# A change to a kernel

A Trainium2 kernel in raw Bass for eight cores. Each change is traced through the code before it is run; then its result is given, and at the end why.

## The inputs

From the reference program:

~~~python
kernel_name = 'mk_prb_d1_jaxref_1024_815be3'
def setup_inputs(seed: int = 0):
    np.random.seed(seed)
    _w = jnp.asarray
    def _L0_attn_setup():
        import jax, jax.numpy as jnp
        import numpy as np
        NUM_HEADS = 16
        EPS = 1e-06
        def _split_heads(t, h):
            b, s, d = t.shape
            return t.reshape(b, s, h, d // h).transpose(0, 2, 1, 3)
        key = jax.random.key(seed)
        ks = jax.random.split(key, 6)
        b, s, d = (4, 4096, 1024)
        scale = 1.0 / np.sqrt(d)
        return {'x': jax.random.normal(ks[0], (b, s, d), dtype=jnp.float32), 'wq': jax.random.normal(ks[1], (d, d), dtype=jnp.float32) * scale, 'wk': jax.random.normal(ks[2], (d, d), dtype=jnp.float32) * scale, 'wv': jax.random.normal(ks[3], (d, d), dtype=jnp.float32) * scale, 'wo': jax.random.normal(ks[4], (d, d), dtype=jnp.float32) * scale, 'bo': jnp.zeros((d,), dtype=jnp.float32)}
    _L0_attn_in = _L0_attn_setup()
    def _L0_ffn_setup():
        import jax, jax.numpy as jnp
        import numpy as np
        DIM = 1024
        def _reference_tuple_inner(x, W_r, W_k, W_v, mu_r, mu_k):
            B, T, C = x.shape
            x_prev = jnp.concatenate([jnp.zeros((B, 1, C), x.dtype), x[:, :-1, :]], axis=1)
            xr = mu_r * x + (1.0 - mu_r) * x_prev
            xk = mu_k * x + (1.0 - mu_k) * x_prev
            r = jax.nn.sigmoid(jnp.einsum('btc,dc->btd', xr, W_r))
            k = jnp.einsum('btc,dc->btd', xk, W_k)
            k_act = jnp.square(jax.nn.relu(k))
            out = r * jnp.einsum('btc,dc->btd', k_act, W_v)
            new_state = x[:, -1, :]
            return (out, new_state)
        key = jax.random.key(seed)
        ks = jax.random.split(key, 6)
        B, T, C = (8, 2048, DIM)
        x = jax.random.normal(ks[0], (B, T, C), dtype=jnp.float32)
        s = 1.0 / np.sqrt(C)
        W_r = jax.random.uniform(ks[1], (C, C), jnp.float32, -s, s)
        W_k = jax.random.uniform(ks[2], (C, C), jnp.float32, -s, s)
        W_v = jax.random.uniform(ks[3], (C, C), jnp.float32, -s, s)
        mu_r = jax.random.uniform(ks[4], (C,), jnp.float32)
        mu_k = jax.random.uniform(ks[5], (C,), jnp.float32)
        return {'x': x, 'W_r': W_r, 'W_k': W_k, 'W_v': W_v, 'mu_r': mu_r, 'mu_k': mu_k}
    _L0_ffn_in = _L0_ffn_setup()
    _d = {
        "L0_attn_x": _L0_attn_in["x"],
        "L0_attn_wq": _L0_attn_in["wq"],
        "L0_attn_wk": _L0_attn_in["wk"],
        "L0_attn_wv": _L0_attn_in["wv"],
        "L0_attn_wo": _L0_attn_in["wo"],
        "L0_attn_bo": _L0_attn_in["bo"],
        "L0_ffn_W_r": _L0_ffn_in["W_r"],
        "L0_ffn_W_k": _L0_ffn_in["W_k"],
        "L0_ffn_W_v": _L0_ffn_in["W_v"],
        "L0_ffn_mu_r": _L0_ffn_in["mu_r"],
        "L0_ffn_mu_k": _L0_ffn_in["mu_k"],
    }
    _x0 = _d["L0_attn_x"]
    _d["L0_attn_x"] = jax.random.normal(jax.random.fold_in(jax.random.key(seed), 1), (16, 4096, 1024), dtype=_x0.dtype)
    del _x0
    return _d
~~~

## The kernel

This version passes the check below. Parts that the changes do not touch are left out, as marked.

~~~python
import numpy as np
import ml_dtypes
import concourse.bass as bass
import concourse.mybir as mybir
from concourse.bass_utils import run_bass_kernel_spmd
F32 = mybir.dt.float32
BF16 = mybir.dt.bfloat16
AF = mybir.ActivationFunctionType
ALU = mybir.AluOpType
WNAMES = ["wq", "wk", "wv", "wo", "wr", "wkf", "wvf"]
P2W = ["wq", "wkf", "wo", "wr", "wvf"]
SEM_NAMES = [
    "d_id", "d_mu", "d_bo", "d_rw0", "d_rw1", "d_rb0", "d_rb1", "d_w0", "d_w1", "d_w2", "d_w3", "d_w4",
    "d_w5", "d_w6", "d_w7", "d_wt", "d_x0", "d_x1", "d_x2", "d_x3", "d_xw0", "d_xw1", "d_xw2", "d_t",
    "d_xn0", "d_xn1", "d_xn2", "d_xn3",
    "d_xf0", "d_xf1", "d_r0", "d_r1", "d_r2", "d_y0", "d_y1", "d_y2", "d_yl",
    "pe_t", "pe_k", "pe_v", "pe_kv",
    "pe_kvt", "pe_p", "pe_q", "pe_den", "pe_kf", "pe_r", "pe_vf", "pe_at",
    "dv_wc", "dv_mean", "dv_tmp", "dv_nv", "dv_nmr", "dv_xn", "dv_xt",
    "dv_kmin", "dv_kf", "dv_ext", "dv_pad", "dv_mr", "dv_mk", "dv_kvt", "dv_p",
    "dv_qmin", "dv_qf", "dv_eps", "dv_rc", "dv_rec", "dv_qn", "dv_u", "dv_w", "dv_y",
    "ac_wc", "ac_sq", "ac_id", "ac_ln", "ac_rstd", "ac_kexp", "ac_v",
# ... lines 23 to 25 left out
def build(S, T):
    C, NCH, TT = 1024, 8, 512
    NT = T // TT
    NG = T // 128
    GPT = TT // 128
    NTILES = S * NT
    NGG = NTILES * GPT
    KVS = 132
    VW = 144
    nc = bass.Bass("TRN2", target_bir_lowering=False)
    x_h = nc.dram_tensor("x", [S, T, C], F32, kind="ExternalInput").ap()
    w_h = {nm: nc.dram_tensor(nm, [2, 128, NCH, 512] if nm in ("wk", "wv") else [128, NCH, C],
                              F32, kind="ExternalInput").ap() for nm in WNAMES}
    bo_h = nc.dram_tensor("bo", [128, C], F32, kind="ExternalInput").ap()
    mu_h = nc.dram_tensor("mu", [128, 2 * NCH], F32, kind="ExternalInput").ap()
    ident_h = nc.dram_tensor("ident", [128, 128], BF16, kind="ExternalInput").ap()
    y_h = nc.dram_tensor("y", [S, T, C], F32, kind="ExternalOutput").ap()
    rec_h = nc.dram_tensor("rec", [2, 128, 512], BF16, kind="Internal").ap()
    xn_h = nc.dram_tensor("xn", [S, T, C], BF16, kind="Internal").ap()
    xnT_h = nc.dram_tensor("xnt", [S, 128, NCH, T], BF16, kind="Internal").ap()
    SBUF_LO, SBUF_HI = 16576, 229344
    cur = [SBUF_LO]
    def sb(name, shape, dtype, cu=cur):
        nbytes = int(np.prod(shape[1:])) * (2 if dtype == BF16 else 4)
        off = (cu[0] + 63) & ~63
        cu[0] = off + nbytes
        assert cu[0] <= SBUF_HI, (name, cu[0])
        return nc.alloc_sbuf_tensor_at(name, list(shape), dtype, offset=off).ap()
    c0 = [cur[0]]
    WT = {nm: sb("WT_" + nm, [128, NCH, 1024], BF16) for nm in P2W + ["wk", "wv"]}
    wst = [sb("wst%d" % i, [128, NCH, 512], F32, c0) for i in range(4)]
    XA = [sb("XA%d" % i, [128, NCH, 512], BF16, c0) for i in range(2)]
    PW = [WT["wk"], WT["wv"]]
    XF = [sb("XF%d" % i, [128, NCH, 528], BF16) for i in range(2)]
# ... lines 60 to 79 left out
    xn_tm = [sb("xn_tm%d" % i, [128, C], BF16, c1) for i in range(3)]
# ... lines 81 to 83 left out
    x_tm = [sb("x_tm%d" % i, [128, C], F32, c1) for i in range(4)]
# ... lines 85 to 94 left out
    PS = [nc.alloc_psum_tensor("B%d" % i, [128, 512], F32).ap() for i in range(8)]
    PB = [p.bitcast(BF16) for p in PS]
    sem = {n: nc.alloc_semaphore(name=n) for n in SEM_NAMES}
    HS = [slice(0, 512), slice(512, 1024)]
    Q4 = [slice(32 * j, 32 * j + 32) for j in range(4)]
    P_DVE = (8, 10, 12, 14)
    def p_done(s, n):
        on_dve = n in P_DVE
        before = sum((m in P_DVE) == on_dve for m in range(n + 1))
        return (sem["dv_p"], len(P_DVE) * s + before) if on_dve else (
            sem["ac_p"], (16 - len(P_DVE)) * s + before)
    P_AT = (1, 2, 4, 5)
    def rows(gg):
        return gg // NG, slice(gg % NG * 128, gg % NG * 128 + 128)
    NS = 8
    def job(gg, h):
        return NS * h + gg if gg < NS else 2 * gg + h
    def slot(gg):
        return gg if gg < NS else gg % 4
    def slot_user(gg):
        return 0 if gg < NS else gg - 7 if gg < NS + 4 else gg - 3
    NR = NTILES - 4
    def xt(ti):
        r = ti % 4 if ti < NR else ti % 2
        return XF[r][:, :, 16:528] if r < 2 else XA[r - 2]
    def xt_user(ti):
        return ti - 4 if ti < NR + 2 else ti - 2
    def xw_count(gg, r):
        return sum(g % 3 == r for g in range(NS, gg + 1))
    def norm1(gg):
        m = gg + (6 if gg < 11 else 7 if gg < 14 else 8)
        return m if m < NGG else None
    def norm2(gg):
        return {10: 17, 13: 21}.get(gg)
    def tensor(pe):
        def x_transposes(gg):
            pe.wait_ge(sem["dv_xn"], gg + 1)
            if gg > 0:
                pe.wait_ge(sem["dv_xt"], gg)
            for c in range(NCH):
                cs = slice(c * 128, (c + 1) * 128)
                t = pe.transpose(PB[7][:, cs], xn_tm[gg % 3][:, cs], ident)
            t.then_inc(sem["pe_t"], 1)
        def k_half(gg, h):
            n, X = job(gg, h), xt(gg // GPT)
            ts = slice(gg % GPT * 128, gg % GPT * 128 + 128)
            if 4 <= n < 2 * NS:
                pe.wait_ge(sem["dv_kf"], n - 3)
            elif 2 * NS <= n < 2 * NS + 2:
                pe.wait_ge(sem["ac_v"], n - 3)
            elif n >= 2 * NS + 2:
                pe.wait_ge(sem["dv_kf"], n - 1)
            b = n % 4 if n < 2 * NS else h
            for c in range(NCH):
                m = pe.matmul(PS[b][:, :], X[:, c, ts], WT["wk"][:, c, HS[h]],
                              start=(c == 0), stop=(c == NCH - 1))
            m.then_inc(sem["pe_k"], 1)
        def v_half(gg, h):
            n, X = job(gg, h), xt(gg // GPT)
            ts = slice(gg % GPT * 128, gg % GPT * 128 + 128)
            if n < 4:
                pe.wait_ge(sem["dv_kf"], 2 * NS - 3 + n)
            elif n < 2 * NS:
                pe.wait_ge(sem["ac_v"], n - 3)
            else:
                pe.wait_ge(sem["ac_v"], n - 1)
            b = n % 4 if n < 2 * NS else 2 + h
            for c in range(NCH):
                m = pe.matmul(PS[b][:, :], X[:, c, ts], WT["wv"][:, c, HS[h]],
                              start=(c == 0), stop=(c == NCH - 1))
            m.then_inc(sem["pe_v"], 1)
        def kv(gg):
            g, p = gg % NG, slot(gg)
            pe.wait_ge(sem["dv_kf"], job(gg, 1) + 1)
            pe.wait_ge(sem["ac_v"], job(gg, 1) + 1)
            if gg > 0 and g == 0:
                pe.wait_ge(sem["dv_ext"], 3 * (gg // NG))
            for pr in range(NCH):
                col = pr % 3 * KVS
                m = pe.matmul(PS[4 + pr // 3][:, col:col + 129],
                              kf_tm[p][:, pr * 128:(pr + 1) * 128], v_tm[p][:, pr, 0:129],
                              start=(g == 0 and pr % 3 == 0),
                              stop=(g == NG - 1 and (pr % 3 == 2 or pr == NCH - 1)))
            m.then_inc(sem["pe_kv"], 1)
        pe.wait_ge(sem["d_id"], 16)
        x_transposes(0)
        x_transposes(1)
        def weight_half(i):
            pe.wait_ge(sem["ac_wc"], 2 * i + 2)
            pe.wait_ge(sem["dv_wc"], 2 * i + 2)
        for h in range(2):
            weight_half(h)
            for gg in range(NS):
                if h == 0:
                    pe.wait_ge(sem["dv_xt"], gg + 1)
                k_half(gg, h)
                if h == 0 and gg == 1:
                    x_transposes(2)
                    x_transposes(3)
                if h == 0 and 2 <= gg <= 5:
                    x_transposes(gg + 2)
        for h in range(2):
            weight_half(2 + h)
            for gg in range(NS):
                v_half(gg, h)
                if h == 1 and gg > 0:
                    kv(gg - 1)
        for gg in range(NS, NGG):
            if gg % GPT == 0:
                pe.wait_ge(sem["d_t"], 16 * NCH * (gg // GPT - 1))
            for h in range(2):
                k_half(gg, h)
                v_half(gg, h)
            kv(gg - 1)
        pe.wait_ge(sem["d_wt"], 16 * 2 * len(P2W))
        for ti in range(NTILES):
            s, i, q = ti // NT, ti % NT, ti % 2
            pe.wait_ge(sem["d_xf%d" % q], 16 * (ti // 2 + 1))
            for dc in range(NCH):
                if dc >= 4:
                    pe.wait_ge(sem["dv_qf"], NCH * ti + dc - 3)
                elif ti > 0 and dc < 2:
                    pe.wait_ge(sem["ac_th"], NCH * ti - 1 + dc)
                elif ti > 0:
                    pe.wait_ge(sem["dv_u"], NCH * ti - 3 + dc)
                elif dc < 2:
                    pe.wait_ge(sem["dv_kf"], 2 * NGG - 1 + dc)
                else:
                    pe.wait_ge(sem["ac_v"], 2 * NGG - 3 + dc)
                for c in range(NCH):
                    m = pe.matmul(PS[dc % 4][:, :], WT["wq"][:, c, dc * 128:(dc + 1) * 128],
                                  XF[q][:, c, 16:528], start=(c == 0), stop=(c == NCH - 1))
                m.then_inc(sem["pe_q"], 1)
                if ti == 0 and dc == 0:
                    kv(NGG - 1)
                if i == 0 and dc == 4:
                    pe.wait_ge(sem["dv_ext"], 3 * (s + 1))
                    if ti == 0:
                        pe.wait_ge(sem["dv_xt"], NS)
                    else:
                        pe.wait_ge(sem["dv_qn"], NCH * ti)
                    for c in range(NCH):
                        t = pe.transpose(PB[7][:, c * 128:(c + 1) * 128], kvblk[s][:, c, :],
                                         ident)
                    t.then_inc(sem["pe_kvt"], 1)
            pe.wait_ge(sem["dv_mk"], NCH * (ti + 1))
            for dc in range(NCH):
                if dc >= 2:
                    pe.wait_ge(sem["ac_rl"], NCH * ti + dc - 1)
                elif ti > 0:
                    pe.wait_ge(sem["dv_w"], NCH * ti - 1 + dc)
                else:
                    pe.wait_ge(sem["dv_ext"], 3 * S)
                for c in range(NCH):
                    m = pe.matmul(PS[4 + dc % 2][:, :], WT["wkf"][:, c, dc * 128:(dc + 1) * 128],
                                  xk[:, c, :], start=(c == 0), stop=(c == NCH - 1))
                m.then_inc(sem["pe_kf"], 1)
# ... lines 252 to 259 left out
                if i == 0 and dc in P_AT:
                    for n in range(4 * P_AT.index(dc), 4 * P_AT.index(dc) + 4):
# ... lines 262 to 267 left out
                        pe.matmul(PS[n % 4][:, :], kvT[:, d, :], WT["wo"][:, d, HS[h]],
                                  start=True, stop=True).then_inc(sem["pe_p"], 1)
            def gate(hi):
                par = hi % 2
# ... lines 272 to 319 left out
    def vector(dve):
        def w_cast(i):
            dve.wait_ge(sem["d_w%d" % i], 16)
            cs = slice(4 * (i % 2) + 2, 4 * (i % 2) + 4)
            dve.tensor_copy(WT["wk" if i < 4 else "wv"][:, cs, HS[i // 2 % 2]],
                            wst[i // 2][:, cs, :]).then_inc(sem["dv_wc"], 1)
        def stats(gg):
            p = gg % 2
            dve.wait_ge(sem["ac_id"], gg + 1)
            dve.tensor_scalar(st["mean"][p], st["xsum"][p], 1.0 / C, None,
                              ALU.mult).then_inc(sem["dv_mean"], 1)
            dve.tensor_scalar(st["tmp"][p], st["sumsq"][p], -1.0 / C, None,
                              ALU.mult).then_inc(sem["dv_tmp"], 1)
            if gg >= 2:
                dve.wait_ge(sem["ac_ln"], gg - 1)
            dve.wait_ge(sem["dv_mean"], gg + 1)
            dve.wait_ge(sem["dv_tmp"], gg + 1)
            dve.scalar_tensor_tensor(st["negvar"][p], st["mean"][p], st["mean"][p],
                                     st["tmp"][p], ALU.mult, ALU.add).then_inc(sem["dv_nv"], 1)
        def apply(gg):
            p = gg % 2
            dve.wait_ge(sem["ac_rstd"], gg + 1)
            dve.tensor_scalar(st["nmr"][p], st["mean"][p], st["rstd"][p], -1.0,
                              ALU.mult, ALU.mult).then_inc(sem["dv_nmr"], 1)
            if gg >= NS + 3:
                dve.wait_ge(sem["d_xw%d" % (gg % 3)], 16 * xw_count(gg - 3, gg % 3))
            elif gg >= 3:
                dve.wait_ge(sem["pe_t"], gg - 2)
            dve.wait_ge(sem["dv_nmr"], gg + 1)
            dve.tensor_scalar(xn_tm[gg % 3], x_tm[gg % 4], st["rstd"][p], st["nmr"][p],
                              ALU.mult, ALU.add).then_inc(sem["dv_xn"], 1)
        def x_evacuate(gg):
            col = 128 * (gg % GPT)
            dve.wait_ge(sem["pe_t"], gg + 1)
            dve.tensor_copy(xt(gg // GPT)[:, :, col:col + 128],
                            PB[7][:, :]).then_inc(sem["dv_xt"], 1)
        def k_min(gg, h):
            n = job(gg, h)
            dve.wait_ge(sem["pe_k"], n + 1)
            if n >= 2:
                dve.wait_ge(sem["ac_kexp"], n - 1)
            b = n % 4 if n < 2 * NS else h
            dve.tensor_scalar(aT[n % 2], PS[b][:, :], 0.0, None, ALU.min).then_inc(sem["dv_kmin"], 1)
        def k_feature(gg, h):
            n = job(gg, h)
            dve.wait_ge(sem["ac_kexp"], n + 1)
            if gg >= NS:
                dve.wait_ge(sem["pe_kv"], slot_user(gg))
            b = n % 4 if n < 2 * NS else h
            dve.scalar_tensor_tensor(kf_tm[slot(gg)][:, HS[h]], PS[b][:, :], 0.0, eT[n % 2],
                                     ALU.max, ALU.add).then_inc(sem["dv_kf"], 1)
        def extract(s, b):
            if b == 0:
                dve.wait_ge(sem["pe_kv"], (s + 1) * NG)
            n = (3, 3, 2)[b]
            kvp = PS[4 + b][:, 0:n * KVS].rearrange("p (n w) -> p n w", w=KVS)
            pr, c0 = slice(3 * b, 3 * b + n), 34 * 3 * b
            dve.tensor_copy(kvblk[s][0:64, pr, 0:64], kvp[0:64, :, 0:64])
            dve.tensor_copy(kvblk[s][64:128, pr, 64:128], kvp[64:128, :, 64:128])
            dve.tensor_copy(km[s][0:64, c0:c0 + 34 * n - 33:34], kvp[0:64, :, 128])
            dve.tensor_copy(km[s][64:128, c0 + 1:c0 + 34 * n - 32:34],
                            kvp[64:128, :, 128]).then_inc(sem["dv_ext"], 1)
        def pad(tj):
            if tj % NT == 0:
                if tj >= 2:
                    dve.wait_ge(sem["pe_q"], NCH * (tj - 1))
                dve.memset(XF[tj % 2][:, :, 0:16], 0.0).then_inc(sem["dv_pad"], 1)
        def mix_first(lo, hi):
            for n in range(lo, hi):
                if n % 2 == 0:
                    mix_r(0, n // 2, PROD0[n // 2 % 2][0])
                else:
                    mix_k(0, n // 2, PROD0[n // 2 % 2][1])
        def mix_r(tj, c, prod):
            n = NCH * tj + c
            if c == 0:
                dve.wait_ge(sem["d_xf%d" % (tj % 2)], 16 * (tj // 2 + 1))
                dve.wait_ge(sem["dv_pad"], tj // NT + 1)
                if tj >= 2:
                    dve.wait_ge(sem["pe_r"], NCH * (tj - 1))
            dve.wait_ge(sem["ac_ar"], n + 1)
            dve.scalar_tensor_tensor(xr[tj % 2][:, c, :], XF[tj % 2][:, c, 15:527],
                                     omu[:, c:c + 1], prod, ALU.mult,
                                     ALU.add).then_inc(sem["dv_mr"], 1)
        def mix_k(tj, c, prod):
            n = NCH * tj + c
            if c == 0 and tj >= 1:
                dve.wait_ge(sem["pe_kf"], NCH * tj)
            dve.wait_ge(sem["ac_ak"], n + 1)
            dve.scalar_tensor_tensor(xk[:, c, :], XF[tj % 2][:, c, 15:527],
                                     omu[:, NCH + c:NCH + c + 1], prod, ALU.mult,
                                     ALU.add).then_inc(sem["dv_mk"], 1)
# ... lines 412 to 414 left out
        stats(1)
        x_evacuate(0)
        apply(1)
        w_cast(0)
        w_cast(1)
        x_evacuate(1)
        stats(2)
        k_min(0, 0)
# ... lines 423 to 425 left out
        apply(3)
        x_evacuate(2)
        for gg in range(1, NS):
            k_min(gg, 0)
            if gg + 3 < NS:
                stats(gg + 3)
            if gg + 2 < NS:
                x_evacuate(gg + 2)
            k_feature(gg, 0)
            if gg + 3 < NS:
# ... lines 436 to 440 left out
        for gg in range(NS):
            k_min(gg, 1)
            k_feature(gg, 1)
            if gg in (1, 2, 5, 7):
                w_cast({1: 4, 2: 5, 5: 6, 7: 7}[gg])
        stats(NS)
        for gg in range(NS, NS + 6):
            if gg + 1 < NS + 6:
                stats(gg + 1)
            apply(gg)
        dve.wait_ge(sem["d_mu"], 16)
        dve.tensor_scalar(omu, mu, -1.0, 1.0, ALU.mult, ALU.add)
        for gg in range(NS, NGG):
            if gg > NS:
                k_feature(gg - 1, 1)
                if norm2(gg - 1):
                    apply(norm2(gg - 1))
            if norm1(gg):
                stats(norm1(gg))
            if gg > NG and gg % NG == 1:
                extract(gg // NG - 1, 0)
            if gg == NGG - 2:
# ... lines 463 to 465 left out
            k_min(gg, 0)
            if gg > NG and gg % NG == 1:
                extract(gg // NG - 1, 1)
            if gg == NGG - 3:
                pad(0)
            if gg == NGG - 2:
                mix_first(3, 4)
            if gg == NGG - 1:
                mix_first(9, 10)
            k_feature(gg, 0)
            if norm1(gg):
                apply(norm1(gg))
            if gg > NG and gg % NG == 1:
                extract(gg // NG - 1, 2)
            if gg == NGG - 3:
                mix_first(0, 1)
            if gg == NGG - 2:
# ... lines 483 to 496 left out
        def q_feature(ti, dc):
            dve.wait_ge(sem["ac_qexp"], NCH * ti + dc + 1)
            if ti == 0 and dc == 0:
                dve.wait_ge(sem["pe_kv"], NGG)
            elif dc == 0:
                dve.wait_ge(sem["pe_at"], NCH * ti)
            dve.scalar_tensor_tensor(qm[:, dc, :], PS[dc % 4][:, :], 0.0, eT[dc % 2],
                                     ALU.max, ALU.add).then_inc(sem["dv_qf"], 1)
        def normalise_q(ti, dc):
            if dc % 4 == 0:
                dve.wait_ge(sem["d_rb%d" % (dc // 4)], 32 * (ti + 1))
            dve.tensor_tensor(qm[:, dc, :], qm[:, dc, :], rb[:, dc, :],
                              ALU.mult).then_inc(sem["dv_qn"], 1)
        for ti in range(NTILES):
            s, i = ti // NT, ti % NT
            for dc in range(NCH):
# ... lines 513 to 523 left out
                dve.tensor_scalar(aT[dc % 2], PS[dc % 4][:, :], 0.0, None,
                                  ALU.min).then_inc(sem["dv_qmin"], 1)
                if ti == 0 and dc == 0:
                    extract(S - 1, 0)
# ... lines 528 to 532 left out
            def p_evacuate(n):
                dve.wait_ge(sem["pe_p"], 16 * s + n + 1)
                dve.tensor_copy(PW[s][:, n // 2, HS[n % 2]],
                                PS[n % 4][:, :]).then_inc(sem["dv_p"], 1)
# ... lines 537 to 552 left out
            for hi in range(NCH * ti, NCH * (ti + 1)):
# ... lines 554 to 556 left out
                dve.scalar_tensor_tensor(th[par], th[par], 1.0, PS[2 + par][:, :],
                                         ALU.add, ALU.mult).then_inc(sem["dv_u"], 1)
                if ti + 1 < NTILES:
                    mix_r(ti + 1, c, aT[c % 2])
                    mix_k(ti + 1, c, eT[c % 2])
# ... lines 562 to 567 left out
                dve.wait_ge(sem["dv_w"], hi + 1)
                dve.tensor_tensor(xb[ga % 3][:, HS[par]], th[par], xb[ga % 3][:, HS[par]],
                                  ALU.add).then_inc(sem["dv_y"], 1)
    def scalar(act):
        def w_cast(i):
            act.wait_ge(sem["d_w%d" % i], 16)
            cs = slice(4 * (i % 2), 4 * (i % 2) + 2)
            act.activation(WT["wk" if i < 4 else "wv"][:, cs, HS[i // 2 % 2]],
                           wst[i // 2][:, cs, :], AF.Identity).then_inc(sem["ac_wc"], 1)
        def sums(gg):
            p = gg % 2
            act.wait_ge(sem["d_x%d" % (gg % 4)], 16 * (gg // 4 + 1))
            if gg >= 1:
                act.wait_ge(sem["ac_id"], gg)
            if gg >= 2:
                act.wait_ge(sem["dv_tmp"], gg - 1)
            act.activation(sq, x_tm[gg % 4], AF.Square,
                           accum_out=st["sumsq"][p]).then_inc(sem["ac_sq"], 1)
            act.wait_ge(sem["ac_sq"], gg + 1)
            act.activation(sq, x_tm[gg % 4], AF.Identity,
                           accum_out=st["xsum"][p]).then_inc(sem["ac_id"], 1)
        def rstd(gg):
            p = gg % 2
            act.wait_ge(sem["dv_nv"], gg + 1)
            if gg >= 2:
                act.wait_ge(sem["dv_xn"], gg - 1)
            act.activation(st["lnv"][p], st["negvar"][p], AF.Ln, scale=-1.0,
                           bias=epsln).then_inc(sem["ac_ln"], 1)
            act.wait_ge(sem["ac_ln"], gg + 1)
            act.activation(st["rstd"][p], st["lnv"][p], AF.Exp,
                           scale=-0.5).then_inc(sem["ac_rstd"], 1)
        def k_exp(gg, h):
            n = job(gg, h)
            act.wait_ge(sem["dv_kmin"], n + 1)
            if n >= 2:
                act.wait_ge(sem["dv_kf"], n - 1)
            act.activation(eT[n % 2], aT[n % 2], AF.Exp).then_inc(sem["ac_kexp"], 1)
        def v_evacuate(gg, h):
            n = job(gg, h)
            act.wait_ge(sem["pe_v"], n + 1)
            if gg >= NS:
                act.wait_ge(sem["pe_kv"], slot_user(gg))
            b = n % 4 if n < 2 * NS else 2 + h
            act.activation(v_tm[slot(gg)][:, 4 * h:4 * h + 4, 0:128],
                           PS[b][:, :].rearrange("p (n w) -> p n w", w=128),
                           AF.Identity).then_inc(sem["ac_v"], 1)
        def products_first(c):
            if c >= 2:
                act.wait_ge(sem["dv_mk"], c - 1)
            else:
                act.wait_ge(sem["dv_xn"], NGG - GPT + c + 1)
            products(0, c, PROD0[c % 2][0], PROD0[c % 2][1])
        def products(tj, c, pr, pk):
            if c == 0:
                act.wait_ge(sem["d_xf%d" % (tj % 2)], 16 * (tj // 2 + 1))
            act.activation(pr, XF[tj % 2][:, c, 16:528], AF.Identity,
                           scale=mu[:, c:c + 1]).then_inc(sem["ac_ar"], 1)
            act.activation(pk, XF[tj % 2][:, c, 16:528], AF.Identity,
                           scale=mu[:, NCH + c:NCH + c + 1]).then_inc(sem["ac_ak"], 1)
        act.wait_ge(sem["gp_init"], 1)
        act.activation(eT[0][:, 0:1], epsln, AF.Square)
        sums(0)
        sums(1)
        rstd(0)
        rstd(1)
        w_cast(0)
        w_cast(1)
        sums(2)
        sums(3)
        rstd(2)
        k_exp(0, 0)
        rstd(3)
        for gg in range(1, NS):
            if gg + 3 < NS:
                sums(gg + 3)
            k_exp(gg, 0)
            if gg + 3 < NS:
                rstd(gg + 3)
            if gg == 5:
                w_cast(2)
            if gg == 6:
                w_cast(3)
        for gg in range(NS):
# ... lines 651 to 653 left out
        for gg in range(NS):
            v_evacuate(gg, 0)
            if gg == 1:
                w_cast(6)
            if gg == 2:
                w_cast(7)
            if gg == 3:
                sums(8)
            if gg == 4:
                sums(9)
            if gg == 5:
                rstd(8)
            if gg == 6:
                sums(10)
                rstd(9)
        for gg in range(NS - 1):
            v_evacuate(gg, 1)
            if gg % 2 == 0:
                rstd(10 + gg // 2)
                sums(11 + gg // 2)
        for gg in range(NS, NGG):
            v_evacuate(gg - 1, 1)
            if norm1(gg) and norm1(gg) + 1 < NGG:
                sums(norm1(gg) + 1)
            if gg == NGG - 2:
                products_first(2)
# ... lines 680 to 682 left out
            if norm1(gg):
                rstd(norm1(gg))
            if gg == NGG - 2:
                products_first(3)
            v_evacuate(gg, 0)
            if norm2(gg):
                sums(norm2(gg) + 1)
            if gg == NGG - 3:
                products_first(0)
# ... lines 692 to 701 left out
        for ti in range(NTILES):
# ... lines 703 to 710 left out
            for dc in range(NCH):
# ... lines 712 to 724 left out
                if i == 0 and dc in P_AT:
                    for n in range(4 * P_AT.index(dc), 4 * P_AT.index(dc) + 4):
                        if n not in P_DVE:
                            act.wait_ge(sem["pe_p"], 16 * s + n + 1)
                            act.activation(PW[s][:, n // 2, HS[n % 2]], PS[n % 4][:, :],
                                           AF.Identity).then_inc(sem["ac_p"], 1)
            for hi in range(NCH * ti, NCH * (ti + 1)):
# ... lines 732 to 737 left out
                act.activation(th[hi % 2], PS[hi % 2][:, :], AF.Tanh,
                               scale=0.5).then_inc(sem["ac_th"], 1)
                if ti + 1 < NTILES:
                    if c >= 2:
                        act.wait_ge(sem["dv_mk"], NCH * (ti + 1) + c - 1)
# ... lines 743 to 745 left out
    def gpsimd(gp):
        gp.memset(epsln, 1e-5)
        for p in range(NS):
            gp.memset(v_tm[p][:, :, 128:129], 1.0)
        for s in range(S):
            gp.memset(km[s], 0.0)
            m = gp.memset(kvblk[s], 0.0)
        m.then_inc(sem["gp_init"], 1)
        gp.wait_ge(sem["ac_wc"], 8)
        gp.wait_ge(sem["dv_wc"], 8)
        for j, nm in enumerate(P2W):
            for h in range(2):
                gp.wait_ge(sem["pe_k"], 2 * (9 + 4 * (2 * j + h)))
                if j == len(P2W) - 1:
                    gp.wait_ge(sem["pe_v"], 2 * GPT * NR)
                    for r in (2, 3):
                        gp.wait_ge(sem["d_xn%d" % r], 16 * (NR // 4))
                gp.dma_start(WT[nm][:, :, HS[h]], w_h[nm][:, :, HS[h]]).then_inc(
                    sem["d_wt"], 16)
        gp.wait_ge(sem["d_bo"], 16)
        gp.wait_ge(sem["pe_q"], 2)
        for ga in range(NGG):
            gp.wait_ge(sem["d_r%d" % (ga % 3)], 16 * (ga // 3 + 1))
            gp.tensor_tensor(xb[ga % 3], xb[ga % 3], bo_bc, ALU.add).then_inc(sem["gp_xb"], 1)
    def sync(sp):
        def load_x(gg):
            s, r = rows(gg)
            if gg >= 4:
                sp.wait_ge(sem["dv_xn"], gg - 3)
            sp.dma_start(x_tm[gg % 4], x_h[s, r, :]).then_inc(sem["d_x%d" % (gg % 4)], 16)
        def load_xf(ti):
            s, i, q = ti // NT, ti % NT, ti % 2
            if i == 0:
                sp.dma_start(XF[q][:, :, 16:528],
                             xnT_h[s, :, :, 0:TT]).then_inc(sem["d_xf%d" % q], 16)
            else:
                sp.dma_start(XF[q][:, :, 0:528],
                             xnT_h[s, :, :, i * TT - 16:(i + 1) * TT]).then_inc(
                    sem["d_xf%d" % q], 16)
        sp.dma_start(ident, ident_h).then_inc(sem["d_id"], 16)
        def load_w(i):
            cs = slice(4 * (i % 2), 4 * (i % 2) + 4)
            sp.dma_start(wst[i // 2][:, cs, :],
                         w_h["wk" if i < 4 else "wv"][i // 2 % 2, :, cs, :]).then_inc(
                sem["d_w%d" % i], 16)
        load_x(0)
        load_x(1)
        load_w(0)
        load_w(1)
        for gg in range(2, 8):
            load_x(gg)
        for i in range(2, 8):
            load_w(i)
        sp.dma_start(mu, mu_h).then_inc(sem["d_mu"], 16)
        def spill(ti):
            s, i, r = ti // NT, ti % NT, ti % 4
            if ti < 2:
                sp.wait_ge(sem["dv_xt"], GPT * (ti + 1))
            else:
                sp.wait_ge(sem["d_t"], 16 * NCH * (ti - 1))
            if ti >= 4:
                sp.wait_ge(sem["d_xn%d" % r], 16 * (ti // 4))
            sp.dma_start(xnT_h[s, :, :, i * TT:(i + 1) * TT], xt(ti)).then_inc(
                sem["d_xn%d" % r], 16)
        def turn(ti):
            s, i, u = ti // NT, ti % NT, xt_user(ti)
            for r in range(3):
                sp.wait_ge(sem["d_xw%d" % r], 16 * xw_count(GPT * (ti + 1) - 1, r))
            if u >= 0:
                sp.wait_ge(sem["pe_v"], job(GPT * (u + 1) - 1, 1) + 1)
                sp.wait_ge(sem["d_xn%d" % (u % 4)], 16 * (u // 4 + 1))
            for c in range(NCH):
                sp.dma_start(xt(ti)[:, c, :],
                             xn_h[s, i * TT:(i + 1) * TT, c * 128:(c + 1) * 128],
                             transpose=True).then_inc(sem["d_t"], 16)
        for gg in range(4, NGG):
            if gg >= NS:
                s, r = rows(gg)
                sp.wait_ge(sem["dv_xn"], gg + 1)
                sp.dma_start(xn_h[s, r, :], xn_tm[gg % 3]).then_inc(sem["d_xw%d" % (gg % 3)], 16)
            if gg + 4 < NGG:
                load_x(gg + 4)
            if gg == NS - 1:
                spill(0)
                spill(1)
            if gg >= NS and gg % GPT == GPT - 1:
                if gg // GPT > 2:
                    spill(gg // GPT - 1)
                turn(gg // GPT)
        spill(NTILES - 1)
        sp.wait_ge(sem["pe_v"], 2 * (NGG - GPT))
        for r in range(4):
            sp.wait_ge(sem["d_xn%d" % r], 16 * (NTILES // 4))
        load_xf(0)
        def load_res(ga):
            s, r = rows(ga)
            if ga >= 3:
                sp.wait_ge(sem["d_y%d" % (ga % 3)], 16 * (ga // 3))
            sp.dma_start(xb[ga % 3], x_h[s, r, :]).then_inc(sem["d_r%d" % (ga % 3)], 16)
        sp.wait_ge(sem["dv_xn"], NGG)
        sp.wait_ge(sem["dv_mk"], NCH)
        load_res(0)
        load_res(1)
        sp.dma_start(bo_bc, bo_h).then_inc(sem["d_bo"], 16)
        for ti in range(NTILES):
            if ti + 1 < NTILES:
                if ti > 0:
                    sp.wait_ge(sem["pe_q"], NCH * ti)
                    sp.wait_ge(sem["dv_mk"], NCH * ti)
                else:
                    sp.wait_ge(sem["pe_v"], 2 * NGG)
                load_xf(ti + 1)
            q = ti % 2
# ... lines 859 to 874 left out
        for h in range(2):
            sp.wait_ge(sem["dv_y"], 2 * NGG - 1 + h)
            sp.dma_start(y_h[s, r, HS[h]], xb[(NGG - 1) % 3][:, HS[h]]).then_inc(
                sem["d_yl"], 16)
        for p in range(3):
# ... lines 880 to 888 left out
_NC_CACHE = {}
def _get_nc(S, T):
    key = (S, T)
    if key not in _NC_CACHE:
        _NC_CACHE[key] = build(S, T)
    return _NC_CACHE[key]
def kernel(L0_attn_x, L0_attn_wq, L0_attn_wk, L0_attn_wv, L0_attn_wo,
# ... lines 896 to 898 left out
    B, T, C = x.shape
    n = 8
    S = B // n
    nc = _get_nc(S, T)
    def w(a):
        return np.ascontiguousarray(np.asarray(a, dtype=np.float32))
    def blocks(a):
        return np.ascontiguousarray(w(a).reshape(C, C // 128, 128).transpose(2, 1, 0))
    def halves(a):
        b = blocks(a)
        return np.ascontiguousarray(b.reshape(128, C // 128, 2, C // 2).transpose(2, 0, 1, 3))
# ... lines 910 to 929 left out
~~~

## The check

Each version is built for the chip and then run in the instruction-level simulator with its race detector on. The run must end, and the outputs must be finite and agree with the reference within bounds. A version can fail by a data race, a semaphore race, a deadlock, NaN or inf, wrong values, a read of memory that it has not written, or a refusal by the build. The simulator fills memory that was never written with NaN and refuses most reads of bytes that still belong to an earlier tile.

## Change 1, to the kernel above

~~~diff
--- before.py
+++ after.py
@@ -11,8 +11,8 @@
 P2W = ["wq", "wkf", "wo", "wr", "wvf"]
 SEM_NAMES = [
     "d_id", "d_mu", "d_bo", "d_rw0", "d_rw1", "d_rb0", "d_rb1", "d_w0", "d_w1", "d_w2", "d_w3", "d_w4",
-    "d_w5", "d_w6", "d_w7", "d_wt", "d_x0", "d_x1", "d_x2", "d_x3", "d_xw0", "d_xw1", "d_xw2", "d_t",
-    "d_xn0", "d_xn1", "d_xn2", "d_xn3",
+    "d_w5", "d_w6", "d_w7", "d_wt", "d_x0", "d_x1", "d_x2", "d_x3", "d_xw0", "d_xw1", "d_xw2", "d_t0", "d_t1", "d_t2", "d_t3", "d_xs0", "d_xs1", "d_xs2",
+    "d_xs3",
     "d_xf0", "d_xf1", "d_r0", "d_r1", "d_r2", "d_y0", "d_y1", "d_y2", "d_yl",
     "pe_t", "pe_k", "pe_v", "pe_kv",
     "pe_kvt", "pe_p", "pe_q", "pe_den", "pe_kf", "pe_r", "pe_vf", "pe_at",
@@ -42,7 +42,6 @@
     y_h = nc.dram_tensor("y", [S, T, C], F32, kind="ExternalOutput").ap()
     rec_h = nc.dram_tensor("rec", [2, 128, 512], BF16, kind="Internal").ap()
     xn_h = nc.dram_tensor("xn", [S, T, C], BF16, kind="Internal").ap()
-    xnT_h = nc.dram_tensor("xnt", [S, 128, NCH, T], BF16, kind="Internal").ap()
     SBUF_LO, SBUF_HI = 16576, 229344
     cur = [SBUF_LO]
     def sb(name, shape, dtype, cu=cur):
@@ -113,19 +112,19 @@
         return gg if gg < NS else gg % 4
     def slot_user(gg):
         return 0 if gg < NS else gg - 7 if gg < NS + 4 else gg - 3
-    NR = NTILES - 4
+    XT = [ti % 4 for ti in range(NTILES - 4)] + [0, 1, 2, 1]
     def xt(ti):
-        r = ti % 4 if ti < NR else ti % 2
-        return XF[r][:, :, 16:528] if r < 2 else XA[r - 2]
+        return XF[XT[ti]][:, :, 16:528] if XT[ti] < 2 else XA[XT[ti] - 2]
     def xt_user(ti):
-        return ti - 4 if ti < NR + 2 else ti - 2
+        return max((t for t in range(ti) if XT[t] == XT[ti]), default=None)
     def xw_count(gg, r):
-        return sum(g % 3 == r for g in range(NS, gg + 1))
+        return sum(g % 3 == r for g in range(gg + 1))
+    NP = 12
     def norm1(gg):
-        m = gg + (6 if gg < 11 else 7 if gg < 14 else 8)
+        m = gg + (5 if gg < 9 else 6 if gg < 11 else 7 if gg < 14 else 8)
         return m if m < NGG else None
     def norm2(gg):
-        return {10: 17, 13: 21}.get(gg)
+        return {8: 14, 10: 17, 13: 21}.get(gg)
     def tensor(pe):
         def x_transposes(gg):
             pe.wait_ge(sem["dv_xn"], gg + 1)
@@ -197,19 +196,26 @@
             weight_half(2 + h)
             for gg in range(NS):
                 v_half(gg, h)
+                if h == 1 and gg == 4:
+                    x_transposes(NS)
                 if h == 1 and gg > 0:
                     kv(gg - 1)
         for gg in range(NS, NGG):
-            if gg % GPT == 0:
-                pe.wait_ge(sem["d_t"], 16 * NCH * (gg // GPT - 1))
+            if gg < NP:
+                pe.wait_ge(sem["dv_xt"], gg + 1)
+            elif gg % GPT == 0:
+                pe.wait_ge(sem["d_t%d" % (gg // GPT % 4)],
+                           16 * NCH * ((gg - NP) // (4 * GPT) + 1))
             for h in range(2):
                 k_half(gg, h)
                 v_half(gg, h)
+                if h == 0 and gg + 1 < NP:
+                    x_transposes(gg + 1)
             kv(gg - 1)
         pe.wait_ge(sem["d_wt"], 16 * 2 * len(P2W))
         for ti in range(NTILES):
             s, i, q = ti // NT, ti % NT, ti % 2
-            pe.wait_ge(sem["d_xf%d" % q], 16 * (ti // 2 + 1))
+            pe.wait_ge(sem["d_xf%d" % q], 16 * NCH * (ti // 2 + 1))
             for dc in range(NCH):
                 if dc >= 4:
                     pe.wait_ge(sem["dv_qf"], NCH * ti + dc - 3)
@@ -230,7 +236,7 @@
                 if i == 0 and dc == 4:
                     pe.wait_ge(sem["dv_ext"], 3 * (s + 1))
                     if ti == 0:
-                        pe.wait_ge(sem["dv_xt"], NS)
+                        pe.wait_ge(sem["dv_xt"], NP)
                     else:
                         pe.wait_ge(sem["dv_qn"], NCH * ti)
                     for c in range(NCH):
@@ -341,10 +347,9 @@
             dve.wait_ge(sem["ac_rstd"], gg + 1)
             dve.tensor_scalar(st["nmr"][p], st["mean"][p], st["rstd"][p], -1.0,
                               ALU.mult, ALU.mult).then_inc(sem["dv_nmr"], 1)
-            if gg >= NS + 3:
+            if gg >= 3:
+                dve.wait_ge(sem["pe_t"], min(gg - 2, NP))
                 dve.wait_ge(sem["d_xw%d" % (gg % 3)], 16 * xw_count(gg - 3, gg % 3))
-            elif gg >= 3:
-                dve.wait_ge(sem["pe_t"], gg - 2)
             dve.wait_ge(sem["dv_nmr"], gg + 1)
             dve.tensor_scalar(xn_tm[gg % 3], x_tm[gg % 4], st["rstd"][p], st["nmr"][p],
                               ALU.mult, ALU.add).then_inc(sem["dv_xn"], 1)
@@ -393,7 +398,7 @@
         def mix_r(tj, c, prod):
             n = NCH * tj + c
             if c == 0:
-                dve.wait_ge(sem["d_xf%d" % (tj % 2)], 16 * (tj // 2 + 1))
+                dve.wait_ge(sem["d_xf%d" % (tj % 2)], 16 * NCH * (tj // 2 + 1))
                 dve.wait_ge(sem["dv_pad"], tj // NT + 1)
                 if tj >= 2:
                     dve.wait_ge(sem["pe_r"], NCH * (tj - 1))
@@ -444,12 +449,13 @@
             if gg in (1, 2, 5, 7):
                 w_cast({1: 4, 2: 5, 5: 6, 7: 7}[gg])
         stats(NS)
-        for gg in range(NS, NS + 6):
-            if gg + 1 < NS + 6:
+        for gg in range(NS, NS + 5):
+            if gg + 1 < NS + 5:
                 stats(gg + 1)
             apply(gg)
         dve.wait_ge(sem["d_mu"], 16)
         dve.tensor_scalar(omu, mu, -1.0, 1.0, ALU.mult, ALU.add)
+        x_evacuate(8)
         for gg in range(NS, NGG):
             if gg > NS:
                 k_feature(gg - 1, 1)
@@ -473,6 +479,8 @@
             if gg == NGG - 1:
                 mix_first(9, 10)
             k_feature(gg, 0)
+            if gg + 1 < NP:
+                x_evacuate(gg + 1)
             if norm1(gg):
                 apply(norm1(gg))
             if gg > NG and gg % NG == 1:
@@ -576,7 +584,10 @@
                            wst[i // 2][:, cs, :], AF.Identity).then_inc(sem["ac_wc"], 1)
         def sums(gg):
             p = gg % 2
-            act.wait_ge(sem["d_x%d" % (gg % 4)], 16 * (gg // 4 + 1))
+            if gg < NP:
+                act.wait_ge(sem["d_x%d" % (gg % 4)], 16 * (gg // 4 + 1))
+            else:
+                act.wait_ge(sem["d_xs%d" % (gg % 4)], 16 * ((gg - NP) // 4 + 1))
             if gg >= 1:
                 act.wait_ge(sem["ac_id"], gg)
             if gg >= 2:
@@ -619,7 +630,7 @@
             products(0, c, PROD0[c % 2][0], PROD0[c % 2][1])
         def products(tj, c, pr, pk):
             if c == 0:
-                act.wait_ge(sem["d_xf%d" % (tj % 2)], 16 * (tj // 2 + 1))
+                act.wait_ge(sem["d_xf%d" % (tj % 2)], 16 * NCH * (tj // 2 + 1))
             act.activation(pr, XF[tj % 2][:, c, 16:528], AF.Identity,
                            scale=mu[:, c:c + 1]).then_inc(sem["ac_ar"], 1)
             act.activation(pk, XF[tj % 2][:, c, 16:528], AF.Identity,
@@ -659,18 +670,14 @@
                 w_cast(7)
             if gg == 3:
                 sums(8)
-            if gg == 4:
-                sums(9)
             if gg == 5:
                 rstd(8)
-            if gg == 6:
-                sums(10)
-                rstd(9)
+                sums(9)
         for gg in range(NS - 1):
             v_evacuate(gg, 1)
             if gg % 2 == 0:
-                rstd(10 + gg // 2)
-                sums(11 + gg // 2)
+                rstd(9 + gg // 2)
+                sums(10 + gg // 2)
         for gg in range(NS, NGG):
             v_evacuate(gg - 1, 1)
             if norm1(gg) and norm1(gg) + 1 < NGG:
@@ -751,17 +758,33 @@
             gp.memset(km[s], 0.0)
             m = gp.memset(kvblk[s], 0.0)
         m.then_inc(sem["gp_init"], 1)
-        gp.wait_ge(sem["ac_wc"], 8)
-        gp.wait_ge(sem["dv_wc"], 8)
-        for j, nm in enumerate(P2W):
-            for h in range(2):
-                gp.wait_ge(sem["pe_k"], 2 * (9 + 4 * (2 * j + h)))
-                if j == len(P2W) - 1:
-                    gp.wait_ge(sem["pe_v"], 2 * GPT * NR)
-                    for r in (2, 3):
-                        gp.wait_ge(sem["d_xn%d" % r], 16 * (NR // 4))
-                gp.dma_start(WT[nm][:, :, HS[h]], w_h[nm][:, :, HS[h]]).then_inc(
-                    sem["d_wt"], 16)
+        def load_weight(j, h):
+            nm = P2W[j]
+            gp.wait_ge(sem["pe_k"], 2 * (9 + 4 * (2 * j + h)))
+            if nm != P2W[-1]:
+                part = (slice(None), slice(None), HS[h])
+            elif h == 0:
+                gp.wait_ge(sem["pe_v"], 2 * GPT * (NTILES - 4))
+                part = (slice(None), slice(4, 8), slice(None))
+            else:
+                gp.wait_ge(sem["pe_v"], 2 * GPT * (NTILES - 1))
+                part = (slice(None), slice(0, 4), slice(None))
+            gp.dma_start(WT[nm][part], w_h[nm][part]).then_inc(sem["d_wt"], 16)
+        for gg in range(NGG):
+            s, r = rows(gg)
+            gp.wait_ge(sem["dv_xn"], gg + 1)
+            gp.dma_start(xn_h[s, r, :], xn_tm[gg % 3]).then_inc(sem["d_xw%d" % (gg % 3)], 16)
+            if NP <= gg + 4 < NGG:
+                s, r = rows(gg + 4)
+                gp.dma_start(x_tm[gg % 4], x_h[s, r, :]).then_inc(sem["d_xs%d" % (gg % 4)], 16)
+            n = (gg - 17) // 4
+            if gg >= 17 and gg % 4 == 1 and n < 2 * len(P2W) - 2:
+                if n == 0:
+                    gp.wait_ge(sem["ac_wc"], 8)
+                    gp.wait_ge(sem["dv_wc"], 8)
+                load_weight(n // 2, n % 2)
+        load_weight(len(P2W) - 1, 0)
+        load_weight(len(P2W) - 1, 1)
         gp.wait_ge(sem["d_bo"], 16)
         gp.wait_ge(sem["pe_q"], 2)
         for ga in range(NGG):
@@ -775,13 +798,12 @@
             sp.dma_start(x_tm[gg % 4], x_h[s, r, :]).then_inc(sem["d_x%d" % (gg % 4)], 16)
         def load_xf(ti):
             s, i, q = ti // NT, ti % NT, ti % 2
-            if i == 0:
-                sp.dma_start(XF[q][:, :, 16:528],
-                             xnT_h[s, :, :, 0:TT]).then_inc(sem["d_xf%d" % q], 16)
-            else:
-                sp.dma_start(XF[q][:, :, 0:528],
-                             xnT_h[s, :, :, i * TT - 16:(i + 1) * TT]).then_inc(
-                    sem["d_xf%d" % q], 16)
+            t0 = 0 if i == 0 else i * TT - 16
+            c0 = 16 if i == 0 else 0
+            for c in range(NCH):
+                sp.dma_start(XF[q][:, c, c0:528],
+                             xn_h[s, t0:(i + 1) * TT, c * 128:(c + 1) * 128],
+                             transpose=True).then_inc(sem["d_xf%d" % q], 16)
         sp.dma_start(ident, ident_h).then_inc(sem["d_id"], 16)
         def load_w(i):
             cs = slice(4 * (i % 2), 4 * (i % 2) + 4)
@@ -797,45 +819,19 @@
         for i in range(2, 8):
             load_w(i)
         sp.dma_start(mu, mu_h).then_inc(sem["d_mu"], 16)
-        def spill(ti):
-            s, i, r = ti // NT, ti % NT, ti % 4
-            if ti < 2:
-                sp.wait_ge(sem["dv_xt"], GPT * (ti + 1))
-            else:
-                sp.wait_ge(sem["d_t"], 16 * NCH * (ti - 1))
-            if ti >= 4:
-                sp.wait_ge(sem["d_xn%d" % r], 16 * (ti // 4))
-            sp.dma_start(xnT_h[s, :, :, i * TT:(i + 1) * TT], xt(ti)).then_inc(
-                sem["d_xn%d" % r], 16)
-        def turn(ti):
+        for gg in range(8, NP):
+            load_x(gg)
+        for ti in range(NP // GPT, NTILES):
             s, i, u = ti // NT, ti % NT, xt_user(ti)
             for r in range(3):
                 sp.wait_ge(sem["d_xw%d" % r], 16 * xw_count(GPT * (ti + 1) - 1, r))
-            if u >= 0:
+            if u is not None:
                 sp.wait_ge(sem["pe_v"], job(GPT * (u + 1) - 1, 1) + 1)
-                sp.wait_ge(sem["d_xn%d" % (u % 4)], 16 * (u // 4 + 1))
             for c in range(NCH):
                 sp.dma_start(xt(ti)[:, c, :],
                              xn_h[s, i * TT:(i + 1) * TT, c * 128:(c + 1) * 128],
-                             transpose=True).then_inc(sem["d_t"], 16)
-        for gg in range(4, NGG):
-            if gg >= NS:
-                s, r = rows(gg)
-                sp.wait_ge(sem["dv_xn"], gg + 1)
-                sp.dma_start(xn_h[s, r, :], xn_tm[gg % 3]).then_inc(sem["d_xw%d" % (gg % 3)], 16)
-            if gg + 4 < NGG:
-                load_x(gg + 4)
-            if gg == NS - 1:
-                spill(0)
-                spill(1)
-            if gg >= NS and gg % GPT == GPT - 1:
-                if gg // GPT > 2:
-                    spill(gg // GPT - 1)
-                turn(gg // GPT)
-        spill(NTILES - 1)
-        sp.wait_ge(sem["pe_v"], 2 * (NGG - GPT))
-        for r in range(4):
-            sp.wait_ge(sem["d_xn%d" % r], 16 * (NTILES // 4))
+                             transpose=True).then_inc(sem["d_t%d" % (ti % 4)], 16)
+        sp.wait_ge(sem["pe_v"], 2 * GPT * (NTILES - 3))
         load_xf(0)
         def load_res(ga):
             s, r = rows(ga)
~~~

### Trace

1. The diff, hunk by hunk.
- Semaphores: `d_t` becomes `d_t0..3`, `d_xn0..3` go, `d_xs0..3` arrive. DRAM tensor `xnT_h` goes.
- `XT` maps 16 tiles to the slots XF0, XF1, XA0, XA1. `xt_user`, `xw_count`, `NP = 12`, `norm1` and `norm2` change.
- PE: `x_transposes(8)` during the V pass, 9 to 11 in the main loop; new waits on `dv_xt`, `d_t%d`, `d_xf%d`.
- DVE: `apply` waits on both `pe_t` and `d_xw`; the early loop covers 8 to 12; `x_evacuate(8)` follows it, and 9 to 11 sit in the main loop.
- ACT: `sums` waits on `d_xs` from group 12; the order of sums and rstd shifts.
- GpSimd: now stores xn, loads x from group 12, and loads weights with `wvf` split by chunk.
- SP: `load_xf` transposes from `xn_h`; spills go; a loop over tiles 3 to 15 issues the transposes.

2. Constants. The inputs give 16 sequences on 8 cores, so S = 2, T = 4096, NT = 8, NG = 32, GPT = 4, NTILES = 16, NGG = 64. `XT` is 0,1,2,3 three times, then 0,1,2,1.

3. Do the tile slots hold? Tile 12 follows 8 in XF0, 13 follows 9 in XF1, 14 follows 10 in XA0, 15 follows 13 in XF1. SP waits `pe_v >= job(GPT * (u + 1) - 1, 1) + 1`. For tile 15 that is job(55,1)+1 = 112, the end of tile 13. PE waits for tile 15 on `d_t3` at 128 * ((60-12)//16 + 1) = 512, which is tiles 3, 7, 11, 15. Tile 14 needs 384 on `d_t2`: tiles 6, 10, 14. Tile 3 needs 128. Each wait takes the full sum of its transposes, and a later tile's transposes on one semaphore are issued only after an earlier tile was consumed. This closes.

4. Is the new `wvf` split safe over XA? `c0` starts where WT starts. Four `wst` of 16 KiB cover wq, wkf, wo, wr; XA0 and XA1, 8 KiB each, lie on chunks 0:4 and 4:8 of wvf. The load of chunks 4:8 waits `pe_v` 96, so tile 11, the last in XA1, is done. Chunks 0:4 wait for 120, so tile 14, the last in XA0, is done. Closed by `2 * GPT * (NTILES - 1)`.

5. x loads. GpSimd loads group gg+4 into `x_tm[gg % 4]` after `dv_xn >= gg + 1`, for gg from 8 to 59. Group 12 is the first on `d_xs0`, and `sums(12)` waits 16 * (0 + 1). SP loads 0 to 11 on `d_x`. One load is in flight per semaphore, because the next one follows the apply of the last. Closed.

6. DMA transpose in `load_xf`: 512 or 528 rows (both multiples of 16), 2-byte elements, an SBUF destination, issued from SP. The row pitch is 1056 bytes and the start column is 0 or 32 bytes, so 32-byte alignment holds on a 64-byte base. These satisfy the limits the Trainium skill gives under DMA Transpose. The transposes in the printed lines all issue from SP, one stream. `load_xf(0)` waits `pe_v` 104, the end of tile 12, the last in XF0; `load_xf(1)` waits for 128, the end of tile 15. Rows of `xn_h` are covered by the three `d_xw` waits for tile 15. Closed.

7. Normalised groups on DVE. The early loop gives 8 to 12. Main loop: gg = 8 gives norm1 = 13 and, an iteration later, norm2 = 14; gg = 9 gives 15; 10 gives 16 and 17; 11 gives 18; 12 gives 19; 13 gives 20 and 21; 14 gives 22. The sequence is contiguous, so counts of `dv_xn` stay in group order.

8. Now the early DVE loop against the transposes. `xn_tm` has three slots, so `apply(gg)` must wait for the readers of group gg-3: `dve.wait_ge(sem["pe_t"], min(gg - 2, NP))` and the `d_xw` wait. By hand:
- apply(8): `pe_t` 6, `d_xw2` at 16 * 2 (groups 2, 5).
- apply(9): `pe_t` 7. apply(10): `pe_t` 8.
- apply(11): `pe_t` 9, meaning `x_transposes(8)` is done.
- apply(12): `pe_t` 10, meaning `x_transposes(9)` is done.
Can each be met where it stands?

9. `x_transposes(0..7)` run in the first K pass, as printed. Their evacuations are `x_evacuate(0)`, (1), (2), then gg + 2 for gg = 1 to 5, so 3 to 7; `dv_xt` reaches 8. `x_transposes(8)` is issued in the V pass at `h == 1 and gg == 4`; it waits `dv_xn >= 9` (apply(8)) and `dv_xt >= 8`. Both come, so `pe_t` reaches 9 and apply(11) passes. GpSimd does not block here: its first weight wait is at gg = 17, and its stores of groups 5 to 9 need only `dv_xn`.

10. `x_transposes(9)` is in the PE main loop at gg = 8, after `k_half(8, 0)` and `v_half(8, 0)`, by `if h == 0 and gg + 1 < NP: x_transposes(gg + 1)`. Two waits precede it. The loop head has `pe.wait_ge(sem["dv_xt"], gg + 1)`, that is 9. Inside, `pe.wait_ge(sem["dv_xt"], gg)` with gg = 9 is also 9. The ninth increment of `dv_xt` is that of `x_evacuate(8)`.

11. Where does DVE issue `x_evacuate(8)`? After the whole early loop:
`for gg in range(NS, NS + 5): ... apply(gg)`, then the `d_mu` wait, the `omu` op, then `x_evacuate(8)`. The loop's last trip is apply(12). DVE takes its queue in order, so `x_evacuate(8)` stands behind the wait `pe_t >= 10`.

12. Is there any other source of the tenth `pe_t` or the ninth `dv_xt`? `pe_t` is raised only in `x_transposes`, whose printed calls up to the PE main loop are 0 to 8, nine in all. `dv_xt` is raised only in `x_evacuate`. Some vector lines are left out (412 to 414, 423 to 425, 436 to 440), but they lie outside this diff, and the printed calls already account for groups 0 to 7. The later wait `dv_xt >= NP` agrees with one evacuation per group, twelve in all.

13. Could the limit `min(gg - 2, NP)` lower the wait? At gg = 12 it is min(10, 12) = 10, so no. The wait is also the true slot condition: group 12 overwrites `xn_tm[0]`, which holds group 9, not yet transposed.

14. The cycle is therefore: DVE in apply(12) waits for `pe_t` 10; PE at the head of group 8 waits for `dv_xt` 9; `x_evacuate(8)` is behind apply(12). GpSimd then waits for `dv_xn` 13, SP for the `d_xw` counts of group 15, and ACT on its next data from PE or DVE. No outside event breaks it.

15. Could something else fail earlier? Before this point the new accesses are GpSimd's stores of groups 0 to 11, guarded by `dv_xn`, with overwrites guarded by `d_xw`, and PE reads guarded by `pe_t`. Bank 7 is rewritten by `x_transposes(8)` only after `dv_xt` 8. Only one store is in flight per `d_xw` semaphore. Nothing fails there, and no operand looks illegal to the build.

16. Forecast: the tile map, weight split and transposes hold up, but a circular wait between DVE at apply(12) and PE at group 8 is met on every schedule, early in the main phase. A deadlock is expected.

Verdict before the run: it deadlocks (chance of passing: 3 in 100).

### Result

The version deadlocked.

~~~text
DeadlockException: Deadlock detected!
simulate(): machine quiescent with 5 timeline(s) still parked — deadlock:
  Core 0: DVE waits for PE, PE waits for DVE.
  Core 0: DVE is stuck at I-9608 (EventSemaphore, just before kernel.py:354): pe_t (Sem140) is 9 and must be >= 10. PE I-596 (Matmult, kernel.py:135) would add 1, but comes 28 instructions after I-568, where PE is stuck; 2 more instructions would add to it.
  Core 0: PE is stuck at I-568 (EventSemaphore, just before kernel.py:148): dv_xt (Sem158) is 8 and must be >= 9. DVE I-9615 (TensorCopy, kernel.py:359) would add 1, but comes 7 instructions after I-9608, where DVE is stuck; 3 more instructions would add to it.
  Core 0: ACT is stuck at I-13841 (EventSemaphore, just before kernel.py:615): dv_kmin (Sem159) is 16 and must be >= 17. DVE I-9625 (TensorScalarPtr, kernel.py:367) would add 1, but comes 17 instructions after I-9608, where DVE is stuck; 111 more instructions would add to it.
  Core 0: PL is stuck at I-16974 (EventSemaphore, just before kernel.py:776): dv_xn (Sem157) is 12 and must be >= 13. DVE I-9611 (TensorScalarPtr, kernel.py:354) would add 1, but comes 3 instructions after I-9608, where DVE is stuck; 51 more instructions would add to it.
  Core 0: SP is stuck at I-17312 (EventSemaphore, just before kernel.py:831): d_xw0 (Sem120) is 64 and must be >= 96. PL I-16975 (DMACopy, kernel.py:776) would add 16, but comes 1 instruction after I-16974, where PL is stuck; 17 more instructions would add to it.
~~~

## Trying a fix

Steps 10 to 14 found the reported fault: DVE wants pe_t 10 with x_evacuate(8) queued behind, while PE wants dv_xt 9. A repair that keeps the three slots and the early transposes must evacuate group 8 before apply(12). The same slip stands once more. norm2(8) = 14 puts apply(14) at the start of DVE's gg = 9, where it needs pe_t 12. The twelfth count is x_transposes(11), which PE issues at gg = 10 behind dv_xt 11, and x_evacuate(10) comes later in DVE's gg = 9. Group 14 really overwrites group 11's slot, so the wait must stay. Making 14 norm1(9) puts apply(14) after x_evacuate(10); 15 becomes norm2(9), and 16 onward keep their places. Moving the work keeps both the three slots and the early transposes.

~~~diff
--- before.py
+++ after.py
@@ -122,8 +122,8 @@
     NP = 12
     def norm1(gg):
-        m = gg + (5 if gg < 9 else 6 if gg < 11 else 7 if gg < 14 else 8)
+        m = gg + (5 if gg < 10 else 6 if gg < 11 else 7 if gg < 14 else 8)
         return m if m < NGG else None
     def norm2(gg):
-        return {8: 14, 10: 17, 13: 21}.get(gg)
+        return {9: 15, 10: 17, 13: 21}.get(gg)
     def tensor(pe):
         def x_transposes(gg):
@@ -453,8 +453,9 @@
             if gg + 1 < NS + 5:
                 stats(gg + 1)
+            if gg == NS + 4:
+                x_evacuate(8)
             apply(gg)
         dve.wait_ge(sem["d_mu"], 16)
         dve.tensor_scalar(omu, mu, -1.0, 1.0, ALU.mult, ALU.add)
-        x_evacuate(8)
         for gg in range(NS, NGG):
             if gg > NS:
~~~

x_evacuate(8) needs only pe_t 9, so PE enters group 8 and supplies pe_t 10. apply(13) then follows x_evacuate(9), and apply(14) follows x_evacuate(10), each after the evacuation that its transpose needs. The norm order stays 13, 14, 15, 16, 17, 18, and ACT's sums and rstd follow it, likely also in the left-out lines. The main risk is a race later, in the transposing loads or the weight split, that the deadlock hid. Chance of passing: 80 in 100.

The patched version passed the check.

The run confirms that no circular wait is left in the simulator; it was not run on a chip. No run tested the `norm1` and `norm2` hunk alone, so the second cycle rests on reading. The patch cures the fault without loosening a wait. `apply(14)` moves later within `gg = 9` and `apply(15)` to the start of `gg = 10`. The forecast's order of ACT's sums and rstd partly guesses at left-out lines.

## Why change 1 failed

The deciding rule comes from the code: on each in-order queue, a wait may not stand ahead of the increment that the other queue needs in order to satisfy it. In the earlier kernel, groups from 11 reused their `xn_tm` slot on the `d_xw` wait alone, since PE transposed no group past 7.

The Trainium skill, under Debugging Trainium Hangs, lists an unsatisfiable set of semaphore waits among the usual causes of a hang, so a chip should hang too (not run).

The trace in hindsight. Steps 10 to 14 decided it.

Step 9 is false in "`x_transposes(0..7)` run in the first K pass": 0 and 1 precede that pass, and 2 to 7 run in it. Step 10 is false in "Two waits precede it": `ac_v` 13, `ac_v` 15 and `dv_xn` 10 also stand before the transpose of group 9. Step 15 is false in "the new accesses are GpSimd's stores of groups 0 to 11": by then GpSimd has also issued the loads of groups 12 to 15 into `x_tm`, which step 5 covers. None of these alters the cycle.

The result supports step 12's counts: nine transposes, and eight evacuations, the latter made with some vector lines left out. Step 7 checked that the groups come in order but not that `apply(14)` could get its `pe_t` where it stands; the second cycle, read in the try, lies there. The patched version leaves the tile map, weight split and transposed loads alone and bears out steps 3 to 6 in the simulator; of step 7 it keeps the contiguous order but changes where 14 and 15 are applied.

To carry over. When a rotating buffer gains a second reader whose stage is itself gated by an evacuation, walk both in-order queues at each slot reuse. Check that the evacuation which frees the next transpose is issued before the write that waits for that transpose, and go on past the first cycle to the last group that has this reader's slot to wait for.
